# Dense-block count of passes 2 and 3, and the SBUF placement of the extra one-hot tiles

A Trainium2 kernel in raw Bass, reviewed for correctness before it was run.

## The reference

~~~python
import numpy as np
import jax
import jax.numpy as jnp
def _softmax(x, axis=-1):
    return jax.nn.softmax(x, axis=axis)
def _gelu(x):
    return jax.nn.gelu(x, approximate=True)
def _silu(x):
    return jax.nn.silu(x)
def _sigmoid(x):
    return jax.nn.sigmoid(x)
def _layernorm(x, axis=-1, eps=1e-05):
    m = jnp.mean(x, axis=axis, keepdims=True)
    v = jnp.var(x, axis=axis, keepdims=True)
    return (x - m) / jnp.sqrt(v + eps)
def _scatter_add(tgt, idx, src, axis=0):
    return tgt.at[idx].add(src)
def _segment_sum(src, seg, n):
    return jax.ops.segment_sum(src, seg, n)
kernel_name = 'mk_gnn_resnorm_d4_gnn_r16_0c8bf1'
def setup_inputs(seed: int=0):
    np.random.seed(seed)
    _w = jnp.asarray
    def _rec_inputs():
        import jax
        import jax.numpy as jnp
        _gk = jax.random.key(seed)
        x = -0.0003713 + 1 * jax.random.normal(jax.random.fold_in(_gk, 1), (6250, 256), jnp.float32)
        _s = jax.random.randint(jax.random.fold_in(_gk, 2), (50000,), 0, 6250, jnp.int32)
        _d = jax.random.randint(jax.random.fold_in(_gk, 3), (50000,), 0, 6250, jnp.int32)
        _loop = jnp.arange(6250, dtype=jnp.int32)
        src = jnp.concatenate([_s, _d, _loop])
        dst = jnp.concatenate([_d, _s, _loop])
        _o = jnp.argsort(dst, stable=True)
        src = src[_o]
        dst = dst[_o]
        edge_weight = jax.random.uniform(jax.random.fold_in(_gk, 12), (106250,), jnp.float32, 0.0, 0.999999)
        return (x, src, dst, edge_weight)
    x, src, dst, edge_weight = _rec_inputs()
    def _L0_gnn_setup():
        import jax, jax.numpy as jnp
        import numpy as np
        N, IN_CH, HEADS, OUT_CH, E = (3125, 256, 4, 64, 50000)
        key = jax.random.key(seed)
        k1, k2, k3, k4, k5 = jax.random.split(key, 5)
        x = jax.random.normal(k1, (N, IN_CH), dtype=jnp.float32)
        edge_index = jax.random.randint(k2, (2, E), 0, N, dtype=jnp.int64)
        bw = float(np.sqrt(6.0 / (IN_CH + HEADS * OUT_CH)))
        ba = float(np.sqrt(6.0 / (HEADS + OUT_CH)))
        weight = jax.random.uniform(k3, (IN_CH, HEADS * OUT_CH), jnp.float32, -bw, bw)
        attn_l = jax.random.uniform(k4, (HEADS, OUT_CH), jnp.float32, -ba, ba)
        attn_r = jax.random.uniform(k5, (HEADS, OUT_CH), jnp.float32, -ba, ba)
        return {'x': x, 'edge_index': edge_index, 'weight': weight, 'attn_l': attn_l, 'attn_r': attn_r}
    _L0_gnn_all = _L0_gnn_setup()
    _L0_gnn_in = {k: v for k, v in _L0_gnn_all.items() if k in ('weight', 'attn_l', 'attn_r')}
    del _L0_gnn_all
    def _L1_gnn_setup():
        import jax, jax.numpy as jnp
        import numpy as np
        N_NODES = 3125
        key = jax.random.key(seed)
        k1, k2, k3 = jax.random.split(key, 3)
        x = jax.random.normal(k1, (N_NODES, 256), dtype=jnp.float32)
        W = jax.random.normal(k2, (256, 256), dtype=jnp.float32) * (1.0 / np.sqrt(256))
        edge_index = jax.random.randint(k3, (2, 100000), 0, N_NODES, dtype=jnp.int64)
        return {'x': x, 'W': W, 'edge_index': edge_index}
    _L1_gnn_all = _L1_gnn_setup()
    _L1_gnn_in = {k: v for k, v in _L1_gnn_all.items() if k in ('W',)}
    del _L1_gnn_all
    def _L2_gnn_setup():
        import jax, jax.numpy as jnp
        import numpy as np
        N_NODES = 3125
        N_EDGES = 100000
        D = 256
        def gcn_layer(x, row, col, w, W, b, n):
            x = x @ W
            deg = jax.ops.segment_sum(w, col, num_segments=n)
            dinv = jnp.where(deg > 0, jax.lax.rsqrt(deg), jnp.zeros((), x.dtype))
            norm = dinv[row] * w * dinv[col]
            out = jax.ops.segment_sum(norm[:, None] * x[row], col, num_segments=n)
            return out + b
        key = jax.random.key(seed)
        ks = jax.random.split(key, 6)
        X = jax.random.normal(ks[0], (N_NODES, D), dtype=jnp.float32)
        edge_index = jax.random.randint(ks[1], (2, N_EDGES), 0, N_NODES, dtype=jnp.int64)
        edge_weight = jax.random.uniform(ks[2], (N_EDGES,), dtype=jnp.float32)
        scale = 1.0 / np.sqrt(D)
        W1 = jax.random.normal(ks[3], (D, D), dtype=jnp.float32) * scale
        b1 = jnp.zeros((D,), dtype=jnp.float32)
        W2 = jax.random.normal(ks[4], (D, D), dtype=jnp.float32) * scale
        b2 = jnp.zeros((D,), dtype=jnp.float32)
        return {'X': X, 'edge_index': edge_index, 'edge_weight': edge_weight, 'W1': W1, 'b1': b1, 'W2': W2, 'b2': b2}
    _L2_gnn_all = _L2_gnn_setup()
    _L2_gnn_in = {k: v for k, v in _L2_gnn_all.items() if k in ('W1', 'b1', 'W2', 'b2')}
    del _L2_gnn_all
    def _L3_gnn_setup():
        import jax, jax.numpy as jnp
        import numpy as np
        key = jax.random.key(seed)
        k1, k2, k3 = jax.random.split(key, 3)
        N, E, D_IN, D_OUT = (6250, 200000, 256, 256)
        x = jax.random.normal(k1, (N, D_IN), dtype=jnp.float32)
        W = jax.random.normal(k2, (D_OUT, D_IN), dtype=jnp.float32) * (1.0 / np.sqrt(D_IN))
        edge_index = jax.random.randint(k3, (2, E), 0, N, dtype=jnp.int32)
        return {'x': x, 'W': W, 'edge_index': edge_index}
    _L3_gnn_all = _L3_gnn_setup()
    _L3_gnn_in = {k: v for k, v in _L3_gnn_all.items() if k in ('W',)}
    del _L3_gnn_all
    return {'x': x, 'src': src, 'dst': dst, 'edge_weight': edge_weight, 'L0_gnn_weight': _L0_gnn_in['weight'], 'L0_gnn_attn_l': _L0_gnn_in['attn_l'], 'L0_gnn_attn_r': _L0_gnn_in['attn_r'], 'L1_gnn_W': _L1_gnn_in['W'], 'L2_gnn_W1': _L2_gnn_in['W1'], 'L2_gnn_b1': _L2_gnn_in['b1'], 'L2_gnn_W2': _L2_gnn_in['W2'], 'L2_gnn_b2': _L2_gnn_in['b2'], 'L3_gnn_W': _L3_gnn_in['W']}
def reference(x, src, dst, edge_weight, L0_gnn_weight, L0_gnn_attn_l, L0_gnn_attn_r, L1_gnn_W, L2_gnn_W1, L2_gnn_b1, L2_gnn_W2, L2_gnn_b2, L3_gnn_W):
    import jax
    import jax.numpy as jnp
    def _L0_gnn_ref(x, edge_index, weight, attn_l, attn_r):
        import jax, jax.numpy as jnp
        import numpy as np
        N, IN_CH, HEADS, OUT_CH, E = (3125, 256, 4, 64, 50000)
        heads, out_ch = attn_l.shape
        n = x.shape[0]
        xt = jnp.matmul(x, weight).reshape(-1, heads, out_ch)
        row, col = (edge_index[0], edge_index[1])
        alpha_l = jnp.einsum('ehd,hd->eh', xt[row], attn_l)
        alpha_r = jnp.einsum('ehd,hd->eh', xt[col], attn_r)
        alpha = jax.nn.softmax(jax.nn.leaky_relu(alpha_l + alpha_r, 0.01), axis=1)
        tmp = jnp.einsum('nh,nhd->nd', alpha[:n], xt[col[:n]])
        out = jnp.broadcast_to(tmp[:, None, :], (n, heads, out_ch))
        return out.reshape(n, heads * out_ch)
    def _L1_gnn_ref(x, W, edge_index):
        import jax, jax.numpy as jnp
        import numpy as np
        N_NODES = 3125
        N = x.shape[0]
        src, dst = (edge_index[0], edge_index[1])
        h = x @ W
        deg = jax.ops.segment_sum(jnp.ones_like(dst, dtype=h.dtype), dst, num_segments=N)
        deg_inv_sqrt = jnp.where(deg > 0, jax.lax.rsqrt(jnp.maximum(deg, 1)), 0.0)
        norm = deg_inv_sqrt[src] * deg_inv_sqrt[dst]
        msgs = h[src] * norm[:, None]
        out = jax.ops.segment_sum(msgs, dst, num_segments=N)
        return out
    def _L2_gnn_ref(X, edge_index, edge_weight, W1, b1, W2, b2):
        import jax, jax.numpy as jnp
        import numpy as np
        N_NODES = 3125
        N_EDGES = 100000
        D = 256
        def gcn_layer(x, row, col, w, W, b, n):
            x = x @ W
            deg = jax.ops.segment_sum(w, col, num_segments=n)
            dinv = jnp.where(deg > 0, jax.lax.rsqrt(deg), jnp.zeros((), x.dtype))
            norm = dinv[row] * w * dinv[col]
            out = jax.ops.segment_sum(norm[:, None] * x[row], col, num_segments=n)
            return out + b
        n = X.shape[0]
        loop = jnp.arange(n, dtype=edge_index.dtype)
        row = jnp.concatenate([edge_index[0], loop])
        col = jnp.concatenate([edge_index[1], loop])
        w = jnp.concatenate([edge_weight, jnp.ones((n,), X.dtype)])
        h = jax.nn.relu(gcn_layer(X, row, col, w, W1, b1, n))
        h = jax.nn.relu(gcn_layer(h, row, col, w, W2, b2, n))
        return h
    def _L3_gnn_ref(x, W, edge_index):
        import jax, jax.numpy as jnp
        import numpy as np
        N = x.shape[0]
        loops = jnp.arange(N, dtype=edge_index.dtype)
        src = jnp.concatenate([edge_index[0], loops])
        dst = jnp.concatenate([edge_index[1], loops])
        deg = jax.ops.segment_sum(jnp.ones_like(src, dtype=x.dtype), src, num_segments=N)
        deg_rsqrt = jax.lax.rsqrt(deg)
        vals = deg_rsqrt[src] * deg_rsqrt[dst]
        h = x @ W.T
        msgs = vals[:, None] * h[dst]
        out = jax.ops.segment_sum(msgs, src, num_segments=N)
        return out
    edge_index = jnp.stack([src, dst])
    x = _layernorm(x + _L0_gnn_ref(x, edge_index, L0_gnn_weight, L0_gnn_attn_l, L0_gnn_attn_r), axis=-1)
    x = _layernorm(x + _L1_gnn_ref(x, L1_gnn_W, edge_index), axis=-1)
    x = _layernorm(x + _L2_gnn_ref(x, edge_index, edge_weight, L2_gnn_W1, L2_gnn_b1, L2_gnn_W2, L2_gnn_b2), axis=-1)
    x = _layernorm(x + _L3_gnn_ref(x, L3_gnn_W, edge_index), axis=-1)
    return x
_drawn_inputs = setup_inputs
def setup_inputs(seed=0):
    import zlib
    import numpy as np
    out = dict(_drawn_inputs(seed))
    spreads = {'L2_gnn_b1': (0.0, 0.1), 'L2_gnn_b2': (0.0, 0.1)}
    factors = {}
    for name, (base, spread) in spreads.items():
        noise = np.random.default_rng([zlib.crc32(name.encode()), seed]).standard_normal(out[name].shape)
        drawn = base * np.exp(spread * noise) if base else spread * noise
        out[name] = jnp.asarray(drawn.astype(out[name].dtype))
    for name, factor in factors.items():
        out[name] = (out[name] * factor).astype(out[name].dtype)
    return out
~~~

## The kernel before

This version passed the check below.

Parts that the change does not touch are left out, as marked.

~~~python
from contextlib import ExitStack
import concourse.bass as bass
from concourse import mybir
F32 = mybir.dt.float32
F32R = mybir.dt.float32r
BF16 = mybir.dt.bfloat16
I32 = mybir.dt.int32
U32 = mybir.dt.uint32
ALU = mybir.AluOpType
ACT = mybir.ActivationFunctionType
AX = mybir.AxisListType
N, D, E = 6250, 256, 106250
P = 128
NBK = 49
LAST = N - (NBK - 1) * P
EC = 831
ETAIL = E - (P - 1) * EC
NC = 18
HC = NC // 2
SPAN = NC * P
NK = NBK * NC
NPR = 25
NPOS = NPR + 1
ND = {2: 22, 3: 22}
NB0 = {p: NBK - n for p, n in ND.items()}
DN0 = {2: 0, 3: ND[2] * 7, 4: (ND[2] + ND[3]) * 7}
NDW = max(ND.values())
NBW = NBK - NDW
D1 = [1, 7, 13, 19]
GB1 = [b for b in range(NBK) if b not in D1]
G1 = {b: n for n, b in enumerate(GB1)}
PW = {b: i for i, b in enumerate([*range(NBW, NBK), *D1])}
NC1 = 13
PERM, FIRST_PAIR, LAST_PAIR = 9, 6, 6
NM1, HOT_AHEAD = 7, 4
CB, NB = 2, 4
NBT = (NPOS + CB - 1) // CB
AHEAD, LEAD, SLACK = {2: 6, 3: 26}, {2: 42, 3: 49}, {2: 10, 3: 24}
TAIL = 2
EPS = 1e-5
NG, NM, NX = 7, 4, 4
GB = 13
GROUPS = [0, 7, 14, 21, 28, 35, 42, 46, 49]
NGRP = len(GROUPS) - 1
GROUP_OF = [sum(b >= g for g in GROUPS[1:]) for b in range(NBK)]
DB = 7
NDEG = (EC + 7) // 8
ROW_AT, WINDOW_AT, TURN_AT = 3, 8, (11, 12, 13)
DIGIT_AT = (20, 21, 22, 23, 24, 25, 26)
DEGREE_AT, ROOT_AT = 31, 32
EARLY_AT = ((7, 14, 18), (20, 32, 34), (33, 39, 44), (34, 44, None), (39, None, None))
AMONG = {28 + 10 * x // 7: x for x in range(14)}
NRAW, SCALE_AT = 5, 38
NSG, PB_ = 13, 7
M0, NMP = 18, 6
MERGED = range(M0, M0 + NMP)
MB0, MB1 = 2 * M0, 2 * (M0 + NMP)
KEPT = [m_ for m_ in range(NSG) if 2 * m_ not in MERGED]
NKEPT = len(KEPT)
NCOL, NOWN = 25, 4
TAIL4 = 8
NG4, NM4, NR4 = 7, 3, 3
SELF = NCOL + NOWN
CAST_PARTS = [(0, 3), (3, 5), (5, 7)]
KEYS_AT = 11
NAW, NR = 4, 3
RINGS, HOTS = {2: 5, 3: 7}, {2: 8, 3: 10}
ROWS_BEFORE, HOTS_BEFORE, SUMS_LATER = {2: 3, 3: 4}, {1: HOT_AHEAD, 2: 2, 3: 3}, {2: 3, 3: 4}
CLOSE_BY = 24
FILL_C = 1
SG = 3
TW = 4
TG = [range(c, min(c + TW, NC)) for c in range(0, NC, TW)]
HEAD = (0, 1, 2, 5, 6, 3, 4)
HEAD_BLOCKS = [PB_ * i + j for i in HEAD for j in range(PB_)]
HEAD_PARTS = [range(0, 4), range(4, PB_)]
NHEAD = 2 * len(HEAD)
class Lane:
    def __init__(self, e):
        self.e, self.past = e, {}
    def wait_ge(self, sem, value):
        if value > self.past.get(sem, 0):
            self.past[sem] = value
            self.e.wait_ge(sem, value)
def rows_of(b):
    return LAST if b == NBK - 1 else P
def group(g):
    return slice(GROUPS[g], GROUPS[g + 1])
def by_due(steps):
    return sorted(steps, key=lambda x: x[0])
def follow_first(groups, blocks_before):
    V_, S_, T_ = [], [], []
    pos = 0
    def put(*step):
        nonlocal pos
        V_.append((pos, step))
        pos += 1
        return pos - 1
    ready = [(0, b) for b in range(blocks_before)]
    groups = list(groups)
    def open_(g):
        for i in range(3):
            k = put("soft", g, i)
        S_.append((k + 1, ("exp", g)))
    open_(groups[0])
    for n, g in enumerate(groups):
        blocks = list(range(GROUPS[g], GROUPS[g + 1]))
        for i in range(3, 6):
            put("soft", g, i)
        stages = ("mul", "mix", "sum", "stat", "aggr")
        for s in range(len(blocks) + len(stages) - 1):
            for j in reversed(range(len(stages))):
                if 0 <= s - j < len(blocks):
                    put(stages[j], blocks[s - j])
        k = put("norm", g, 0)
        S_.append((k + 1, ("root", g)))
        if n + 1 < len(groups):
            open_(groups[n + 1])
        for i in range(1, 6):
            k = put("norm", g, i)
        for i, b in enumerate(blocks):
            S_.append((k + 1 + i, ("normalize", b)))
            if blocks_before > 0:
                ready.append((k + 2 + i, b))
    k = 0
    for at_, b in ready:
        k = max(at_, k)
        T_.extend([(k, ("turn", b)), (k + 5, ("multiply", b))])
        S_.extend([(k + 1, ("turned", b)), (k + 6, ("table", b))])
        k += 4
    return by_due(V_), by_due(S_), by_due(T_)
EARLY = len(EARLY_AT)
LATE = range(GROUPS[EARLY], NBK)
BEHIND = [g for g, at_ in enumerate(EARLY_AT) if at_[2] is None]
SHARED = list(range(GROUPS[BEHIND[0]], NBK))[1::2]
def follow_late():
    V_, S_, T_ = [], [], []
    pos = 0
    def put(*step):
        nonlocal pos
        V_.append((pos, step))
        pos += 1
        return pos - 1
    for i in range(3):
        k = put("soft", EARLY, i)
    S_.append((4, ("exp", EARLY)))
    for n, g in enumerate(BEHIND):
        if EARLY_AT[g][1] is None:
            S_.append((8, ("root", g)))
        S_ += [(9 + 18 * n + 3 * i, ("normalize", b)) for i, b in enumerate(range(GROUPS[g], GROUPS[g + 1])) if b not in SHARED]
    for i in range(3, 6):
        put("soft", EARLY, i)
    ready = [(0, b) for b in range(len(AMONG), LATE[0])]
    stages = ("mul", "mix", "sum", "stat", "aggr")
    waiting = []
    def norm(g):
        for i in range(1, 6):
            k = put("norm", g, i)
        for i, b in enumerate(range(GROUPS[g], GROUPS[g + 1])):
            if b not in SHARED:
                S_.append((k + 1 + i, ("normalize", b)))
            ready.append((k + 3 + i, b))
    for s in range(len(LATE) + len(stages) - 1):
        for j in reversed(range(len(stages))):
            if 0 <= s - j < len(LATE):
                b = LATE[s - j]
                put(stages[j], b)
                if stages[j] == "aggr" and b + 1 in GROUPS:
                    k = put("norm", GROUP_OF[b], 0)
                    S_.append((k + 1, ("root", GROUP_OF[b])))
                    waiting.append((s + 2, GROUP_OF[b]))
        while waiting and waiting[0][0] <= s:
            norm(waiting.pop(0)[1])
    put("tops", 0)
    for _, g in waiting:
        norm(g)
    k = 0
    for at_, b in ready:
        k = max(at_, k)
        T_.extend([(k, ("turn", b)), (k + 4, ("multiply", b))])
        S_.extend([(k + 1, ("turned", b)), (k + 5, ("table", b))])
        k += 3
    S_ += [(k + 3, ("build", "dup", 0)), (k + 6, ("build", "totals", 0)), (k + 9, ("build", "cells", 0))]
    T_ += [(k + 5, ("build", "totals", 0)), (k + 6, ("build", "rank", 0)), (k + 7, ("build", "rank2", 0))]
    T_ += [(k + 8, ("build", "permute", 0, c)) for c in range(NC)]
    return by_due(V_), by_due(S_), by_due(T_)
BUILD0 = [("tops", 1), ("cellhot", 0), ("pieces",), ("pick", 0), ("pick2", 0), ("pack", 0), ("full", 0), ("over", 0), ("less", 0), ("slots", 0), ("load", 0),
          *(("place", 0, c) for c in range(0, NC, SG))]
FIRST = [follow_first([g], 0) for g in range(EARLY)] + [follow_late()]
def first_early():
    out = [[] for _ in range(NBK)]
    for g, (e, r, n) in enumerate(EARLY_AT):
        if r is not None:
            out[r].append(("root", g))
        out[e].append(("exp", g))
        if n is not None:
            for i, b in enumerate(range(GROUPS[g], GROUPS[g + 1])):
                out[min(n + i, NBK - 1)].append(("normalize", b))
    for b in range(NRAW):
        out[SCALE_AT + b].append(("scale", b))
    return out
FIRST_EARLY = first_early()
def first_order():
    turns, products = [], []
    for b in range(NBK):
        turns += [("edge", 2 * b), ("edge", 2 * b + 1)]
        if b >= 1:
            products.append(("rows", b - 1))
        if b - 1 in AMONG:
            products.append(("table", AMONG[b - 1]))
        if b in AMONG:
            turns.append(("table", AMONG[b]))
    products.append(("rows", NBK - 1))
    for _, (kind, b, *_) in FIRST[EARLY][2]:
        if kind != "build":
            (turns if kind == "turn" else products).append(("table", b))
    return turns, products
TURNS0, PRODUCTS0 = first_order()
TURN0, PRODUCT0 = ({x: i for i, x in enumerate(order)} for order in (TURNS0, PRODUCTS0))
NX0 = 6
def chunks_of(p):
    return (len(GB1) if p == 1 else NB0[p]) * NC
def dense_of(p, k):
    return min(ND[p] * NBK, LEAD[p] + k * (ND[p] * NBK - LEAD[p]) // (chunks_of(p) - SLACK[p]))
def early_units(p, k):
    return min(AHEAD[3], TAIL * max(0, k + 1 - (chunks_of(2) - SLACK[2]))) if p == 2 else 0
def build_order():
    dense = {(2 * d + 1) * NBK // (2 * NDW): NBW + d for d in range(NDW)}
    others = iter(range(NBW))
    return [dense[i] if i in dense else next(others) for i in range(NBK)]
BORDER = build_order()
def pace():
# ... lines 233 to 235 left out
PACE = pace()
# ... lines 237 to 240 left out
COLUMNS = columns()
COLUMNS_AT = {ks[-1] - NG + 1: i for i, ks in enumerate(COLUMNS) if i > 1}
# ... lines 243 to 256 left out
ORDER = {0: list(range(NBK)), **{p: [b for _, b in complete(p)] for p in (1, 2, 3)}}
PLACE = {p: {b: i for i, b in enumerate(order)} for p, order in ORDER.items()}
def follow_pass(p):
    V_, S_, T_ = [], [], []
# ... lines 261 to 301 left out
FOLLOW = [None] + [follow_pass(p) for p in (1, 2, 3)]
# ... lines 303 to 319 left out
BATCHES = [(i, batch) for i, b in enumerate(BORDER) for batch in batches_of(b)]
BATCH = {(BATCHES[n_][0], j): (n_, q) for n_ in range(len(BATCHES)) for q, j in enumerate(BATCHES[n_][1])}
PAIRED = [(i, j) for i, b in enumerate(BORDER) for j in positions_of(b) if pair_at(b, j) not in MERGED]
# ... lines 323 to 331 left out
PAIR_COUNT = numbered((i, j) for i, j in PAIRED if ends_bank(BORDER[i], j) or (plain(BORDER[i]) and ends_batch(i, j)))
COUNT_COUNT, WEIGH_COUNT = (numbered((i, j) for i, b in enumerate(BORDER) if dense(b) for j in range(NPOS) if ends_bank(b, j) or ends_batch(i, j))
# ... lines 334 to 352 left out
def build_steps():
    V_, S_, T_ = [], [], []
# ... lines 355 to 397 left out
BUILD = build_steps()
def head_steps():
    V_, S_, T_ = [], [], []
    end = chunks_of(3)
    k0 = min(k for k in range(end) if dense_of(3, k) >= ND[3] * NBK) + 2
    there = {b: d + 1 for d, (kind, b) in FOLLOW[3][1] if kind == "table"}
    k = 0
# ... lines 405 to 411 left out
HEAD_STEPS = head_steps()
# ... lines 413 to 443 left out
def general(nc, ctx, a, out, XS, TAB, settled):
    sb = lambda n, s, d=F32: ctx.enter_context(nc.sbuf_tensor(n, s, d))
    GX, GA = sb("GX", [P, NBK, D]), sb("GA", [P, NBK, D])
# ... lines 447 to 463 left out
    GP = [ctx.enter_context(nc.psum_tensor(f"GP{i}", [P, 512], F32)) for i in range(8)]
    s_gv, s_gp, s_ga, s_gi, s_gd, s_gz, s_gq, s_gs, s_go = (
        ctx.enter_context(nc.semaphore(f"s_g_{n}")) for n in ("v", "p", "a", "i", "d", "z", "q", "s", "o"))
    s_gg = {q: ctx.enter_context(nc.semaphore(f"s_g_g{q}")) for q in (1, 2, 3, 4)}
# ... lines 468 to 590 left out
    def tensor(e):
# ... lines 592 to 618 left out
        for q in (1, 2, 3, 4):
            for b in range(NBK):
# ... lines 621 to 628 left out
                W_ = gWt if q == 4 else gW[q - 1]
# ... lines 630 to 636 left out
        e.memset(gone[:, :], 1.0).then_inc(s_gq, 1)
        for q in (1, 2, 3, 4):
            e.wait_ge(s_gs, 16 * NBK * q)
            e.wait_ge(s_gz, 16 * 4)
            for g in range(len(groups)):
                base = at[("sum", q), g]
                with e.Fori(0, EC) as i:
                    e.wait_ge(s_gv, i * 4 + (base + 3))
                    e.wait_ge(s_gq, i + (gg0[q] + g * EC + 1))
                    e.tensor_tensor(gseen[:, :], gone[:, :], gone[:, :], ALU.mult).then_inc(s_gq, 1)
                    e.indirect_dma_start(gG[:, :], None, TAB[q],
                                         bass.IndirectOffsetOnAxis(ap=gic[:, 0:1], axis=0)).then_inc(s_gg[q], 16)
    def sync(e):
        def dma(dst, src, s_):
            e.dma_start(dst, src).then_inc(s_, 16)
        e.wait_ge(s_gv, at["begin"])
        for t_, n_ in ((gki[0], "dst"), (gki[1], "src"), (gw, "edge_weight")):
            dma(t_[0:112, :], a[n_][0:112 * EC].rearrange("(p c) -> p c", c=EC), s_gd)
            dma(t_[112:127, :], a[n_][112 * EC:127 * EC].rearrange("(p c) -> p c", c=EC), s_gd)
            dma(t_[127:128, 0:ETAIL], a[n_][127 * EC:E].rearrange("(p c) -> p c", p=1), s_gd)
        dma(GX[:, :, :].rearrange("p b d -> p (b d)"), XS, s_gd)
        for t_, n_ in zip(gW, ("L1_gnn_W", "L2_gnn_W1", "L2_gnn_W2", "L3_gnn_W")):
            dma(t_[:, :, :], a[n_].rearrange("(t p) d -> p t d", p=P), s_gd)
        for t_, n_ in zip(gb, ("L2_gnn_b1", "L2_gnn_b2")):
            dma(t_[:, :], a[n_].rearrange("(o d) -> o d", o=1).to_broadcast([P, D]), s_gd)
        for q in (1, 2, 3, 4):
            dma(TAB[q][0:1, :], gz[0:1, 0:D], s_gz)
        for q in (1, 2, 3, 4):
            for b in range(NBK):
                e.wait_ge(s_gv, at["tab", q, b])
                dma(TAB[q][1 + b * P:1 + b * P + rows_of(b), :], GA[0:rows_of(b), b, :], s_gs)
        for b in range(NBK):
            e.wait_ge(s_gv, at["norm", 4, b])
            dma(out[b * P:b * P + rows_of(b), :], GX[0:rows_of(b), b, :], s_go)
        e.wait_ge(s_go, NBK * 16)
    return vector, scalar, tensor, gpsimd, sync
def program(nc, a, out):
    dr = lambda n, s, d=F32: nc.dram_tensor(n, s, d, kind="Internal").ap()
    TAB = [None] + [dr(f"T{i}", (N + 1, D)) for i in range(1, 5)]
    XS = dr("XS", (P, NBK * D))
    AT = dr("AT", (NSG, P, NBK * 512), BF16)
    AT0 = dr("AT0", (P, NBK * 512))
    AW = dr("AW", (NDW, P, 2 * NPR * P))
    with ExitStack() as ctx:
        flag = ctx.enter_context(nc.sbuf_tensor("flag", [1, 1], I32))
        named = {}
        def sem(n):
            if n not in named:
                named[n] = ctx.enter_context(nc.semaphore(n))
            return named[n]
        def tiles(stack):
            return lambda n, s, d=F32: stack.enter_context(nc.sbuf_tensor(n, s, d))
        whole = ExitStack()
        sb = tiles(whole)
        X = sb("X", [P, NBK, D])
        st, mv = sb("st", [P, NBK, 6]), sb("mv", [P, NBK, 2])
        q2 = sb("q2", [P, NBK, 2])
        rq = [sb(f"rq{i}", [P, NBK, 2]) for i in range(5)]
        nmr, dk = sb("nmr", [P, NBK]), sb("dk", [P, NBK])
        d1, d2, d3 = (sb(f"d{i}", [P, NBK]) for i in range(3))
        rstd = rq[4]
        bank = [whole.enter_context(nc.psum_tensor(f"PS{i}", [P, 512], F32)) for i in range(8)]
        PA, PT, PH, PR, PC = bank[0:2], bank[2], bank[3], bank[4], bank[5]
        PB = [bank[6], bank[7]]
        half = lambda t_, i: t_[:, (i % 2) * D:(i % 2 + 1) * D]
        bank1 = lambda b: PT if b in D1 else PA[G1[b] % 2]
        turns = lambda i: (PT, PA[1])[i % 2] if i < 3 * NBK else bank1(ORDER[1][i - 3 * NBK]) if i < 4 * NBK else PT
        projected = lambda p, b: (PH, PA[0])[b % 2] if p == 1 else bank1(b) if p == 2 else PH
        last = ExitStack()
        sb = tiles(last)
        HH = sb("HH", [P, 2, NBK, D], F32R)
        cr = [sb(f"cr{i}", [P, PB_, 512], F32R) for i in range(2)]
        br = [sb(f"br{i}", [P, PB_, 512], BF16) for i in range(3)]
        last.close()
        passes = ExitStack()
        sb = tiles(passes)
        H = sb("H", [P, NBK, D])
        rows4 = ExitStack()
        sb = tiles(rows4)
        H4 = sb("H4", [P, NBK, D])
        aw = [sb(f"aw{i}", [P, 7, P]) for i in range(NAW)]
        rows4.close()
        early = ExitStack()
        sb = tiles(early)
        win = sb("win", [P, 3, HC * P], I32)
        fst, rowi = sb("fst", [P, 2], I32), sb("rowi", [P, 1], U32)
        fstf, row98, o98, part, thr = (sb(n_, [P, 1]) for n_ in ("fstf", "row98", "o98", "part", "thr"))
        irep16 = sb("irep16", [P, 16, 6], BF16)
        dhb = [sb(f"dhb{i}", [P, 3 * DB, 16, 6], BF16) for i in range(2)]
        dha = [sb(f"dha{i}", [P, 3 * DB, 8, 6], BF16) for i in range(2)]
        adig, bdig = sb("adig", [P, NBK, NC], BF16), sb("bdig", [P, NBK, NC], BF16)
        ti = sb("ti", [P, NBK, NC], I32)
        pick8 = sb("pick8", [P, 8, P])
        mask6 = sb("mask6", [P, 8, 6])
        m6 = sb("m6", [P, DB, 48])
        dsum = sb("dsum", [P, NBK, 8])
        W1 = sb("Wt0", [P, 2, D])
        al, alb = sb("al", [P, NBK, 4]), sb("alb", [P, NBK, 4])
        amx, asum = sb("amx", [P, NBK]), sb("asum", [P, NBK])
        srcN, dstN = sb("srcN", [P, NBK], U32), sb("dstN", [P, NBK], U32)
        cnt = sb("cnt", [P, 2 * NBK])
        off98, pi = sb("off98", [P, 1]), [sb(f"pi{i}", [P, 1], I32) for i in range(3)]
        st98, sti = sb("st98", [P, 1]), sb("sti", [P, 1], U32)
        degI, dkI = sb("degI", [P, NBK]), sb("dkI", [P, NBK])
        keyi = sb("keyi", [P, EC], I32)
        early.close()
        late = ExitStack()
        sb = tiles(late)
        first_rows_ = sb("first_rows_", [P, KEYS_AT, D])
        keyS = sb("keyS", [P, EC], I32)
        tS = [sb(f"tS{i}", [P, EC], I32) for i in range(2)]
        merging = sb("merging", [P, 1572])
        late.close()
        sb = tiles(passes)
        celltab = sb("celltab", [P, NPR, NPOS], BF16)
        iob, irepD = sb("iob", [P, D], BF16), sb("irepD", [P, P, CB], BF16)
        OH = [sb(f"OH{i}", [P, NC, NPOS], BF16) for i in range(2)]
        OT = [sb(f"OT{i}", [P, NC, NMP], BF16) for i in range(2)]
        OHP = sb("OHP", [P, NC, 5, NPOS], BF16)
        sel, slot0 = sb("sel", [P, NC, NPOS + NMP]), sb("slot0", [P, NC])
        celld = [sb(f"celld{i}", [P, NC, 2], BF16) for i in range(2)]
        topd = [sb(f"topd{i}", [P, NC, 2], BF16) for i in range(2)]
        payd = [sb(f"payd{i}", [P, NC, 5, 2], BF16) for i in range(2)]
        S = sb("S", [P, HC, P], BF16)
        soh = [sb(f"soh{i}", [P, CB, D], BF16) for i in range(NB)]
        doh = [sb(f"doh{i}", [P, P, CB], BF16) for i in range(NB)]
        atp = [sb(f"atp{i}", [P, 512], BF16) for i in range(4)]
        wdoh = [sb(f"wdoh{i}", [P, 3, P, CB], BF16) for i in range(NB)]
        awp = [sb(f"awp{i}", [P, 512]) for i in range(3)]
        atf = [sb(f"atf{i}", [P, 512]) for i in range(2)]
        cf = [sb(f"cf{i}", [P, 512]) for i in range(2)]
        cellsG = sb("cellsG", [P, 2, NMP, NBK + 1], BF16)
        ownG = sb("ownG", [P, 2, 2 * NMP, 2], BF16)
        pay2 = sb("pay2", [P, NBK, 2, NC], BF16)
        slots, most = sb("slots", [P, NC]), sb("most", [P, NC])
        slot2 = sb("slot2", [P, NC, 2], BF16)
        top, topA = sb("top", [P, NBK, NC], BF16), sb("topA", [P, NBK, NC], BF16)
        clb = [sb(f"clb{i}", [P, 5, NPOS], BF16) for i in range(2)]
        clf = [sb(f"clf{i}", [P, NPOS, 2], BF16) for i in range(2)]
        clw = [sb(f"clw{i}", [P, NPOS]) for i in range(2)]
        payw = sb("payw", [P, len(PW), 3, NC], BF16)
        cell = sb("cell", [P, NBK, NC], BF16)
        lowerb, onesb, identb = (sb(n_, [P, P], BF16) for n_ in ("lowerb", "onesb", "identb"))
        prefix = sb("prefix", [P, NC * NPOS], BF16)
        prefixT = sb("prefixT", [P, NC * NMP], BF16)
        celltop, owntop = sb("celltop", [P, NMP], BF16), sb("owntop", [P, 2 * NMP], BF16)
        counted = [sb(f"counted{i}", [P, len(TG) + 1], BF16) for i in range(2)]
        fill2 = sb("fill2", [P, FILL_C])
        M_more = [sb(f"M{i}", [P, P]) for i in range(NM, NM1)]
        behind_pieces = sb("behind_pieces", [P, 136])
        second = ExitStack()
        W2 = tiles(second)("Wt1", [P, 2, D])
        second.close()
        R3 = sb("R3", [P, 2 * D], F32R)
        Gs = sb("Gs", [P, NG, D + 1])
        G = [Gs[:, i, :] for i in range(NG)]
        onehots = ExitStack()
        M = [tiles(onehots)(f"M{i}", [P, P]) for i in range(NM)] + M_more
        onehots.close()
        Mr = [sb(f"Mr{i}", [P, P], F32R) for i in range(NM)]
        def hots_behind(name, dtype):
            edges = ExitStack()
            t_ = tiles(edges)(name, [P, NBK, NC], dtype)
            edges.close()
            sb(f"{name}_kept", [P, NBW, NC], dtype)
            Mr.extend([sb(f"Mr{len(Mr) + i}", [P, P], F32R) for i in range(3)])
            sb(f"{name}_rest", [P, 16])
            return t_
        idx = hots_behind("idx", U32)
        dlo = sb("dlo", [P, NBK, NC])
        wD = hots_behind("wD", F32)
        iot, ident, ones = sb("iot", [P, P]), sb("ident", [P, P]), sb("ones", [P, P])
        pid = sb("pid", [P, 1])
        base128 = sb("base128", [P, NBK])
        W0 = sb("W0", [P, 2, 264])
        W3 = sb("Wt2", [P, 2, D])
        staged = ExitStack()
        tst = tiles(staged)("tst", [P, 2, D])
        staged.close()
        R4 = sb("R4", [P, 2 * D], F32R)
        W4, W4r = W0, tst
        b1 = sb("bc0", [P, D])
        unused = lambda t_: t_[:, NBW:NBK, :].rearrange("p b c -> p (b c)")
        b2 = unused(dlo)[:, 0:D]
        hb = [sb(f"hb{i}", [P, D]) for i in range(3)]
        atl, atr, wtmp = hb
        xT = [sb(f"xT{i}", [P, 2, P]) for i in range(NX // 2)]
        R = [sb(f"R{i}", [P, 2 * D], F32R) for i in range(NR - 1)]
        turned2 = ExitStack()
        xT += [tiles(turned2)(f"xT{i}", [P, 2, P]) for i in range(NX // 2, NX)]
        turned2.close()
        R.append(sb(f"R{NR - 1}", [P, 2 * D], F32R))
        R += [R3, R4]
        fourth = ExitStack()
        sb = tiles(fourth)
        key4, idx4 = sb("key4", [P, NMP, 2, SELF + 1]), sb("idx4", [P, NMP, 2, NCOL + NOWN], U32)
        degrees_ = ExitStack()
        sb = tiles(degrees_)
        hi, lof = sb("hi", [P, EC], BF16), sb("lof", [P, EC], BF16)
        irep2 = sb("irep2", [P, P, 2], BF16)
        big = [sb(f"big{i}", [P, 8 * (P + NBK)], BF16) for i in range(2)]
        degrees_.close()
        third = ExitStack()
        R += [tiles(third)(f"R{i}", [P, 2 * D], F32R) for i in range(len(R), RINGS[3])]
        third.close()
        sb = tiles(fourth)
        G4 = sb("G4", [P, NG4, D])
        Mr4 = [sb(f"Mr4{i}", [P, P], F32R) for i in range(NM4)]
        iot4 = sb("iot4", [P, P])
        fourth.close()
        sb = tiles(passes)
        counts1 = sb("counts1", [P, NBK * P], BF16)
        wrest = counts1[:, :].bitcast(F32)[:, 0:len(PW) * NC].rearrange("p (b c) -> p b c", c=NC)
        xT0 = xT + [counts1[:, (8 + i) * 2 * D:(9 + i) * 2 * D].bitcast(F32).rearrange("p (t n) -> p t n", t=2) for i in range(NX0 - NX)]
        edges4, bad4 = sb("edges4", [P, 1]), sb("bad4", [P, 3])
        tot, bad, ok = sb("tot", [P, 1]), sb("bad", [P, 1]), sb("ok", [P, 3])
        rt = [sb(f"rt{i}", [P, NBK]) for i in range(4)]
        rs = rt
        degS = sb("degS", [P, NBK])
        nodes = win[:, 2, 0:2 * P].rearrange("p (i n) -> p i n", i=2)
        apart = ti[:, 0:NPOS, :].rearrange("p b c -> p (b c)")
        apartT = ti[:, NPOS:NPOS + NMP, :].rearrange("p b c -> p (b c)")
        turnsT = dhb[0][:, :, :, :].rearrange("p g t i -> p (g t i)").bitcast(I32)[:, NPOS * NC:(NPOS + NMP) * NC]
        TC, TR = NC * NMP, NPOS * NC + len(TG)
        turns_ = dhb[0][:, :, :, :].rearrange("p g t i -> p (g t i)").bitcast(I32)[:, 0:NPOS * NC]
        junk = win[:, 0, 0:EC].bitcast(BF16)[:, 0:EC]
        heads = lambda t_: t_.rearrange("p (h d) -> p h d", h=4)
        KD, KS = (win[0:2 * NBK, i, :] for i in range(2))
        KW = win[0:2 * NBK, 2, :].bitcast(F32)
        s_v = sem("s_v")
        at = {}
        s_io, s_tr, s_xt, s_pj, s_ev = sem("s_io"), sem("s_tr"), sem("s_xt"), sem("s_pj"), sem("s_ev")
        s_mm, s_nt, s_st, s_wn, s_tot = sem("s_mm"), sem("s_nt"), sem("s_st"), sem("s_wn"), sem("s_tot")
        s_rw, s_ng, s_tw = sem("s_rw"), sem("s_ng"), sem("s_tw")
        s_dg, s_ds, s_sqd, s_ex, s_sq, s_nm, s_hid = (sem(n_) for n_ in ("s_dg", "s_ds", "s_sqd", "s_ex", "s_sq", "s_nm", "s_hid"))
        s_rk, s_pm, s_ce, s_pc, s_ar = sem("s_rk"), sem("s_pm"), sem("s_ce"), sem("s_pc"), sem("s_ar")
        s_tc, s_te, s_ct, s_du = (sem(n_) for n_ in ("s_tc", "s_te", "s_ct", "s_du"))
        s_cc, s_kc, s_cf, s_u1 = (sem(n_) for n_ in ("s_cc", "s_kc", "s_cf", "s_u1"))
        s_wg, s_kw, s_wc, s_dn, s_lo, s_hi = (sem(n_) for n_ in ("s_wg", "s_kw", "s_wc", "s_dn", "s_lo", "s_hi"))
        s_ap, s_wp = [sem(f"s_ap{i}") for i in range(4)], [sem(f"s_wp{i}") for i in range(3)]
        s_af = [sem(f"s_af{i}") for i in range(2)]
        s_el, s_e4 = [sem(f"s_el{i}") for i in range(4)], sem("s_e4")
        s_la = [sem(f"s_la{i}") for i in range(NAW)]
        s_t2 = [sem(f"s_t2{i}") for i in range(2)]
        s_t3, s_h3 = [sem(f"s_t3{i}") for i in range(2)], [sem(f"s_h3{i}") for i in range(8)]
        s_dgs, s_sq3, s_bad, s_w4, s_wt = sem("s_dgs"), sem("s_sq3"), sem("s_bad"), sem("s_w4"), sem("s_wt")
        s_cv, s_ca, s_p4, s_ld = sem("s_cv"), sem("s_ca"), sem("s_p4"), [sem(f"s_ld{i}") for i in range(3)]
        s_rk2, s_rw4, s_m4 = sem("s_rk2"), sem("s_rw4"), sem("s_m4")
        s_t4 = [sem(f"s_t4{i}") for i in range(4)]
        s_g4 = [sem(f"s_g4{i}") for i in range(NG4)]
        s_tb1, s_sc = sem("s_tb1"), sem("s_sc")
        s_g = [sem(f"s_g{i}") for i in range(NG)]
        s_xs, s_out = sem("s_xs"), sem("s_out")
        L = {n: sem(f"l_{n}") for n in ("w0", "dst0", "dst1", "row", "atl", "atr", "sN", "sNt", "dN", "dNt", "src", "win",
                                        "W1", "W2", "W3", "W4", "b1", "b2")}
        l_x = [sem(f"l_x{i}") for i in range(9)]
        def gather_of(n):
            return n % NG, 16 * (n // NG + 1)
        MOFF = {1: 0, 2: chunks_of(1), 3: chunks_of(1) + chunks_of(2), 4: chunks_of(1) + chunks_of(2) + chunks_of(3)}
        def ring(sizes):
            used_by, out = {}, {}
            for p in (2, 3):
                for k in range(chunks_of(p)):
                    m, i = MOFF[p] + k, k % sizes[p]
                    out[m] = i, used_by.get(i, MOFF[2] - 1) + 1
                    used_by[i] = m
            return out
        ROWS_AT, HOTS_AT = ring(RINGS), ring(HOTS)
        block_of = lambda p, k: GB1[k // NC] if p == 1 else k // NC
        def pass_gather(p, k):
            return 2 * NBK + MOFF[p] + k
        def turn_at(p, i):
            return 2 * NBK + (p - 1) * NBK + i
        def turn_of(p, b):
            return TURN0["table", b] if p == 1 else turn_at(p, PLACE[p - 1][b])
        def project_at(p, i):
            return NBK + (p - 1) * NBK + i
        def project_of(p, b):
            return PRODUCT0["table", b] if p == 1 else project_at(p, PLACE[p - 1][b])
        def project_with(n):
            if n >= len(TURNS0):
                return n - NBK
            kind, i = TURNS0[n]
            return PRODUCT0["rows", i // 2] if kind == "edge" else PRODUCT0["table", i]
        def places(n):
            return NX0 if n < len(TURNS0) else NX if n < turn_at(3, 0) else NX // 2
        def xT_of(n):
            return (xT0 if n < len(TURNS0) else xT)[n % places(n)]
        def slot_free(w, n):
            m = n - NG - 2 * NBK
            if m < 0:
                w.wait_ge(s_tr, TURN0["edge", n - NG] + 1)
            elif m < MOFF[2]:
                w.wait_ge(s_mm, m + 1)
            else:
                w.wait_ge(s_v, at["low", m])
        def weighed_before(i):
            return sum(b >= NBW for b in BORDER[:i])
        def counted_before(i):
            return sum(b in D1 for b in BORDER[:i])
        def fills():
            return [(kind, i, m_) for i, b in enumerate(BORDER) for m_ in range(NSG)
                    for kind in (("keep", "keepw") if b >= NBW else ("keep", "keepc") if b in D1 else ("keep",))
                    if kind != "keep" or m_ in KEPT]
        FILLS = fills()
        FILL = {x: i for i, x in enumerate(FILLS)}
        RING = [PB[0], PB[1], PH]
        def fill_bank(*which):
            return RING[FILL[which] % 3]
        def kept(kind, i, m_):
            if kind == "keepc":
                return s_kc, counted_before(i) * NSG + m_ + 1
            return (s_ar, i * NKEPT + KEPT.index(m_) + 1) if kind == "keep" else (s_kw, weighed_before(i) * NSG + m_ + 1)
        def fill_free(w, *which):
            i = FILL[which] - 3
            if i >= 0:
                w.wait_ge(*kept(*FILLS[i]))
        def read_through(w):
            w.wait_ge(s_pm, NC // SG * NBK)
            w.wait_ge(s_ce, NBK)
            w.wait_ge(s_pc, len(PAIR_COUNT))
            w.wait_ge(s_wg, len(WEIGH_COUNT))
            w.wait_ge(s_tw, NBT * NDW)
            w.wait_ge(s_cc, len(COUNT_COUNT))
            w.wait_ge(s_v, at["bad"])
            for i in range(3):
                w.wait_ge(s_wp[i], 16 * len(range(i, NSG, 3)))
        def built(w):
            for i in range(4):
                w.wait_ge(s_ap[i], 16 * len(range(i, NBK * (NKEPT - 1), 4)))
            for i in range(2):
                w.wait_ge(s_af[i], 16 * len(range(i, NBK, 2)))
# ... lines 969 to 1000 left out
        PIECES = [(g, i) for g in KEPT[1:] for i in range(PB_)]
        wide = lambda g: 512 if g < NSG - 1 else P
        blocks_of = lambda g: range(4 * g, min(4 * g + 4, NBK))
        SIX = [PR, PC, PB[0], PB[1], PA[0], PA[1]]
# ... lines 1005 to 1023 left out
        def vector(e):
# ... lines 1025 to 1134 left out
            def soft(g, i):
                s7 = group(g) if g < EARLY else slice(LATE[0], NBK)
                n7 = s7.stop - s7.start
                A_, B_ = al[:, s7, :], alb[:, s7, :]
# ... lines 1139 to 1405 left out
            def onehot(p, k):
# ... lines 1407 to 1411 left out
                else:
                    hot, read = HOTS_AT[m]
                    w.wait_ge(s_mm, read)
                    ins = e.tensor_scalar(Mr[hot][:, :], iot[:, :], dlo[:, b, c:c + 1], None, ALU.is_equal)
                done(ins, ("M", m))
                if p > 1:
# ... lines 1418 to 1485 left out
            def behind_(step):
# ... lines 1487 to 1515 left out
                elif kind == "cellhot":
                    O_ = OH[j]
# ... lines 1518 to 1540 left out
                elif kind == "full":
                    after(("pick", i))
                    for g0, g1, t0 in merged_columns(own):
                        O_ = OH[j][:, :, t0:t0 + g1 - g0]
# ... lines 1545 to 2012 left out
        def tensor(e):
# ... lines 2014 to 2072 left out
            WT = {1: W1, 2: W2, 3: W3, 4: W4}
            WS = {1: "W1", 2: "W2", 3: "W3"}
# ... lines 2075 to 2112 left out
            def behind_(step):
# ... lines 2114 to 2126 left out
                if kind == "totals":
                    O_ = OH[i % 2]
# ... lines 2129 to 2138 left out
                elif kind == "rank":
                    O_ = OH[i % 2]
# ... lines 2141 to 2228 left out
            def unit(p, u):
# ... lines 2230 to 2233 left out
                if s_ == 0:
                    if d >= 2:
                        w.wait_ge(s_v, at["bias", b - 2] if p == 3 else at["sum", 2, b - 2])
                    elif p == 3:
                        w.wait_ge(s_v, at["sum", 2, NBK - 2 + (d - ND[2]) % 2])
                    else:
                        w.wait_ge(s_ar, NBK * NKEPT)
# ... lines 2241 to 2259 left out
            def aggregate(p):
                other = behind(p, 2)
                end = chunks_of(p)
                for k in range(end):
# ... lines 2264 to 2290 left out
                    else:
                        e.matmul(ps, Mr[HOTS_AT[m][0]][:, :], R[ROWS_AT[m][0]][:, :], start=c == 0, stop=c == NC - 1).then_inc(s_mm, 1)
                    for step in other[k]:
                        behind_(step)
# ... lines 2295 to 2426 left out
        def sync(e):
# ... lines 2428 to 2483 left out
            def loads(p):
                free = lambda u: min(k for k in range(chunks_of(p) + 1) if dense_of(p, k) >= u)
                return [(free(max(0, 7 * (n_ - NAW + 1))), (load, p, n_)) for n_ in range(ND[p] * 7)]
            def stores(p):
                return [(d + 1 + (ROWS_BEFORE[p] if p > 1 else 0), (store, p + 1, s_[1])) for d, s_ in FOLLOW[p][1] if s_[0] == "table"]
# ... lines 2489 to 2578 left out
def kernel(**inputs):
# ... lines 2580 to 2584 left out
    for name, v in inputs.items():
        v = np.ascontiguousarray(v)
        arrays[f"in_{name}"] = v
        args[name] = nc.dram_tensor(f"in_{name}", v.shape, mybir.dt.from_np(v.dtype), kind="ExternalInput").ap()
    out = nc.dram_tensor("out_0", (N, D), F32, kind="ExternalOutput").ap()
# ... lines 2590 to 2593 left out
~~~

## The change

The change moves two destination blocks per pass from the dense route (stored weight matrices multiplied from `aw`) back to the gathered route, so `ND` drops from 22 to 20 in passes 2 and 3. `NBW` rises to 29, so the dead tails of `idx` and `wD` shrink and can hold only two spare one-hot tiles each instead of three. `HOTS[3]` is cut from 10 to 8 to match, and the `_rest` fillers are resized so that each overlay still covers the full `[P, NBK, NC]` tile.

~~~diff
--- before.py
+++ after.py
@@ -20,9 +20,9 @@
 SPAN = NC * P
 NK = NBK * NC
 NPR = 25
 NPOS = NPR + 1
-ND = {2: 22, 3: 22}
+ND = {2: 20, 3: 20}
 NB0 = {p: NBK - n for p, n in ND.items()}
 DN0 = {2: 0, 3: ND[2] * 7, 4: (ND[2] + ND[3]) * 7}
 NDW = max(ND.values())
 NBW = NBK - NDW
@@ -63,9 +63,9 @@
 SELF = NCOL + NOWN
 CAST_PARTS = [(0, 3), (3, 5), (5, 7)]
 KEYS_AT = 11
 NAW, NR = 4, 3
-RINGS, HOTS = {2: 5, 3: 7}, {2: 8, 3: 10}
+RINGS, HOTS = {2: 5, 3: 7}, {2: 8, 3: 8}
 ROWS_BEFORE, HOTS_BEFORE, SUMS_LATER = {2: 3, 3: 4}, {1: HOT_AHEAD, 2: 2, 3: 3}, {2: 3, 3: 4}
 CLOSE_BY = 24
 FILL_C = 1
 SG = 3
@@ -798,10 +798,10 @@
             edges = ExitStack()
             t_ = tiles(edges)(name, [P, NBK, NC], dtype)
             edges.close()
             sb(f"{name}_kept", [P, NBW, NC], dtype)
-            Mr.extend([sb(f"Mr{len(Mr) + i}", [P, P], F32R) for i in range(3)])
-            sb(f"{name}_rest", [P, 16])
+            Mr.extend([sb(f"Mr{len(Mr) + i}", [P, P], F32R) for i in range(2)])
+            sb(f"{name}_rest", [P, 104])
             return t_
         idx = hots_behind("idx", U32)
         dlo = sb("dlo", [P, NBK, NC])
         wD = hots_behind("wD", F32)
~~~

## The check

The check is the build for the chip, then a run in the instruction-level simulator with its race detector on. The run must end, and the outputs must be finite and agree with the reference within bounds. The ways it can end:

A. it passes
B. a data race: two accesses to the same memory (SBUF, PSUM or DRAM) that nothing orders, a PSUM bank conflict among them
C. a semaphore race: a wait that different increments can meet, or an increment or clear that is not ordered with a wait and can change what the wait sees
D. deadlock or hang: instructions wait on each other for ever, whether the build finds the cycle, the simulator stops, or the run times out
E. NaN or inf turns up in an output or on the way
F. wrong values: finite, but they differ from the reference by more than the check allows
G. a read of memory that was never written or still holds another tile's data, or an access out of bounds
H. the build refuses the kernel: no space, an operand or instruction that the hardware rules do not allow, or a check of the builder such as low-precision accumulation
I. the chip stops the program with an error

## The review, before the run

**One-hot ring.** `Mr` now has 4 + 2 + 2 = 8 tiles, and both rings in `HOTS` are 8, so `Mr[hot]` stays in range. A first use in pass 2 waits on `s_mm` for all of pass 1 (`used_by.get(i, MOFF[2] - 1) + 1`). The later waits come from the same `ring` function, so overwriting the dead tails of `idx` and `wD` stays ordered.

**Overlay of `idx` and `wD`.** The full tile takes 882 words. The kept part, two tiles and the rest come to 522 + 256 + 104 = 882. With 32-byte rounding this is 2112 + 1024 + 416 = 3552 bytes, which equals 3528 rounded up. The old sizes 1952 + 1536 + 64 also give 3552, so the author evidently counts in 32-byte steps. `dlo` is not disturbed.

**`b2`.** `unused(dlo)` is now 20 × 18 = 360 columns and 256 are taken. Safe.

**Dense schedule.** There are 980 units in each pass, and pass 2 has 522 chunks. `dense_of` still reaches the total at `chunks_of(p) - SLACK[p]`. The bank expression `(d - ND[2]) % 2` keeps its parity because 22 and 20 are both even. `DN0` follows `ND`. `D1` lies below 29. `build_order` places 20 distinct dense positions. No count mismatch is visible.

**What else scales with `ND`.** `payw = sb("payw", [P, len(PW), 3, NC], BF16)` does. `len(PW)` falls from 26 to 24, so the tile goes from 2808 bytes (2816 rounded) to 2592. Every later tile of `passes` outside the tails of `idx` and `wD` slides down by 224 bytes. The overlays opened right after `H` do not slide.

- `rows4` starts right after `H`. `H4` is 50176 bytes and `aw` is 4 × 3584 = 14336, so it ends at 64512.
- The tiles from `celltab` to `behind_pieces` start at the same address. Rounded to 32 bytes, they reach 55808 before `payw`.
- Before the change they continue to 58624 after `payw`, 62528 after `fill2`, 64064 after `M_more` and 64608 after `behind_pieces`. `R3` then starts 96 bytes past `aw[3]`.
- After the change the same sum gives 64384. `R3` and the `W2` that shares its place now start 128 bytes before `aw[3]` ends.

So columns 96–127 of `aw[3][:, 6, :]` are the same bytes as `R3[:, 0:32]`.

**Are both live together?** Yes. `R += [R3, R4]` makes `R3` slot 3 of the row ring. `RINGS` is 5 in pass 2 and 7 in pass 3, so slot 3 is in use in both. The scalar and vector engines fill the slot and `e.matmul(ps, Mr[...], R[ROWS_AT[m][0]][:, :], ...)` reads it.

Meanwhile `sync` streams `ND[p] * 7` = 140 loads per pass through the four `aw` slots. Loads are paced by dense units. Row writes are paced by `s_mm` and the gathers. Nothing makes every `aw[3]` load wait for the reader of `R3`, nor every row write wait for the dense product that reads `aw[3]`, because the two were meant to be disjoint.

A DMA write therefore runs unordered against a scalar write and a matmul read, in pass 2 already. Without a detector the dense weights and the gathered rows would corrupt each other.

`cr[0]` (offset 100352 to 114688 from `H`) ends where `aw` ends, so it meets `R3`, now at 114560, in the same 128 bytes. That is a second collision if the head of pass 4 fills `cr[0]` during pass 3.

**Other overlays.** `early` ends near 49600 and `late` near 27536, both below `payw`, so the slide does not matter to them. Total SBUF use does not grow, so space is not the issue.

**Doubt.** The result rests on 32-byte rounding of each tile. The fillers support it, and so does the 96-byte margin the old version had. With unpadded tiles the old version would already have collided. With 64-byte rounding there would be room.

The least trusted place is the boundary between `behind_pieces` and `R3`, which moves with `len(PW)`.

A 9%, B 80%, C 1%, D 3%, E 1%, F 4%, G 1%, H 1%, I 0%

Forecast: B

## The result

The version failed with a data race.

~~~text
RaceCondition: Single-core race (core 0)
READ(Wt1) without proper synchronization with prior op WRITE(aw3) that updates s_la3 to 16, but this READ only waited on s_la3 >= 0. The prior op is SDMA packets on HWDGE queue of SP (qSPDynamicHW) engines 0,1,2,3,4,5,6,7,8,9,10,11,12,13,14,15 (#879 on engine 0).
Prior Instruction I-64160 :  SP DMACopy wait:S[s_mm]>=810 out=[dt.float32@aw3_set:[[896, 128], [1, 896]]] in=[dt.float32@AW_set+2688:[[6400, 128], [1, 896]]] queue=qSPDynamicHW mode=Copy oob_is_err=True cce_op=AluOpType.bypass single_packet=False ant_dge_precooked=True  update:S[s_la3]+=16
Current Instruction I-42434 :  PE Matmult wait:S[s_ev]>=146 out=[dt.float32@PS0_set:[[512, 128], [1, 256]]] in=[dt.float32@Wt1_set:[[512, 128], [1, 256]], dt.float32@xT3_set:[[256, 128], [1, 128]]] start_tensor_calc=True stop_tensor_calc=False tile_size=(128, 128) tile_position=(0, 0) 
~~~

## The repair

A later version passed the same check. Against the failing version:

~~~diff
--- before.py
+++ after.py
@@ -769,18 +769,19 @@
         ownG = sb("ownG", [P, 2, 2 * NMP, 2], BF16)
         pay2 = sb("pay2", [P, NBK, 2, NC], BF16)
         slots, most = sb("slots", [P, NC]), sb("most", [P, NC])
         slot2 = sb("slot2", [P, NC, 2], BF16)
         top, topA = sb("top", [P, NBK, NC], BF16), sb("topA", [P, NBK, NC], BF16)
         clb = [sb(f"clb{i}", [P, 5, NPOS], BF16) for i in range(2)]
         clf = [sb(f"clf{i}", [P, NPOS, 2], BF16) for i in range(2)]
         clw = [sb(f"clw{i}", [P, NPOS]) for i in range(2)]
         payw = sb("payw", [P, len(PW), 3, NC], BF16)
+        sb("behind_payw", [P, 56])
         cell = sb("cell", [P, NBK, NC], BF16)
         lowerb, onesb, identb = (sb(n_, [P, P], BF16) for n_ in ("lowerb", "onesb", "identb"))
         prefix = sb("prefix", [P, NC * NPOS], BF16)
         prefixT = sb("prefixT", [P, NC * NMP], BF16)
         celltop, owntop = sb("celltop", [P, NMP], BF16), sb("owntop", [P, 2 * NMP], BF16)
         counted = [sb(f"counted{i}", [P, len(TG) + 1], BF16) for i in range(2)]
         fill2 = sb("fill2", [P, FILL_C])
         M_more = [sb(f"M{i}", [P, P]) for i in range(NM, NM1)]
         behind_pieces = sb("behind_pieces", [P, 136])
~~~

## Why

**The fault.** The tile placement in SBUF depends on `ND` in one place that the change did not compensate: `payw = sb("payw", [P, len(PW), 3, NC], BF16)`. `PW` has one entry per dense block plus the four in `D1`, so `len(PW)` falls from 26 to 24. The tile shrinks from 2808 bytes (2816 when rounded up to 32) to 2592, and every later tile of `passes` outside the tails of `idx` and `wD` moves down by 224 bytes.

The tiles of `rows4` do not move. They start right after `H`: `H4` takes 50176 bytes and four `aw` tiles of 3584 follow, so `aw[3]` ends at 64512.

Summed from the same start with 32-byte rounding, the tiles up to and including `behind_pieces` end at 64608 before the change and at 64384 after it. `W2` (named `Wt1`) is placed there, its stack is closed, and `R3` takes the same bytes. The old gap of 96 bytes becomes an overlap of 128. Words 864–895 of `aw[3]` are now words 0–31 of `Wt1` and of `R3`.

**The order of events.** In `loads`, load `n_ = 3` has `free(max(0, 7 * (n_ - NAW + 1)))` = `free(0)`. Since `dense_of(2, 0)` is 42, that is k = 0; it is the wait on `s_mm` that lets the first load of `aw[3]` go at the start of pass 2.

The tool's write matches. Its source offset 2688 is 3 × 896, and it waits for `S[s_mm]>=810`, which is 45 × 18, the chunk count of pass 1.

That wait covers nothing that the PE issues after pass 1's last aggregation product. A projection through `W2` for the second table was still to run on the PE. The reported matmul reads 256 words from the start of each `Wt1` row, so it covers the overlapped words. It waits on `s_ev` and never on `s_la3`, because the two tiles were meant to be disjoint. Hence "only waited on s_la3 >= 0".

**The repair.** The one added line, `sb("behind_payw", [P, 56])`, is 224 bytes, exactly the rounded loss. `R3` and `Wt1` return to 64608, 96 bytes past `aw[3]`. This is a cure: the accesses no longer share bytes, and no wait was added or relaxed.

The repaired version keeps `ND` at 20, `HOTS[3]` at 8, two extra `Mr` tiles per overlay and the `_rest` fillers of 104. It passes, so those lines are not at fault in themselves; `ND` matters only through `len(PW)`.

**Not settled.** The report stops at the first pair. The overlap of `R3` with `aw[3]` in the row rings, and with `cr[0]`, which ends at the same address as `aw[3]`, follows from the layout, but no run shows a race there. The lines that count `s_ev` are left out, so which block's projection was caught is not proved. The rounding to 32 bytes is nowhere printed; it is inferred from the fillers, and the size of the repair agrees with it.

## On a chip

Yes, the fault is there too. The two tiles share 128 bytes of every partition, so a load that lands first puts stored dense weights into the first 32 columns of `W2`'s first half, and the projections that follow give wrong table rows; how many, if any, depends on timing. This rests on the printed layout and waits, and on the Trainium skill's "Trainium Architecture — The Big Picture", which calls unsynchronised concurrent access to the same memory a real hazard.

## The review in hindsight

The review named the right case and the right cause. The deciding step was its question "What else scales with `ND`", which led to `payw` and then to the sum 64384 against 64512. The tool's pair is `aw3` against `Wt1`, and the review had written "`R3` and the `W2` that shares its place now start 128 bytes before `aw[3]` ends".

Its flaw lies in the step from overlap to race. Under "Are both live together?" it argued only for `R3` as slot 3 of the row ring, and placed the race between row writes, matmul reads and the `aw[3]` loads. The detector met an earlier pair: the very first load of `aw[3]` against a projection that still used `W2`.

The visible code pointed there in part. `free(max(0, 7 * (n_ - NAW + 1)))` gives 0 for the first four loads, and `W2` is the older tenant of those bytes; the wait on `s_mm`, which the report shows, lets `aw[3]` be filled once pass 1's chunks are done. Its statement that the `aw[3]` loads are not all ordered against `R3` concerned lines that are left out, and the run does not test it.

## What to carry to other kernels

When a constant sizes a tile in a hand-packed SBUF layout with closed scopes, list every tile whose shape depends on it and recompute the start of each later tile against the end of every overlay opened earlier. A tile that shrinks can cause a collision as surely as one that grows. For each overlap found, take every tenant of the bytes in time order, because the first conflict may involve an older one. Check that a transfer's start condition covers all earlier readers and writers of those bytes: here the count of aggregation products said nothing about the trailing projections.
